# A change to a kernel

A Trainium2 kernel in raw Bass. Each change is traced through the code before it is run; then its result is given, and at the end why.

## The inputs

From the reference program:

~~~python
kernel_name = 'mk_dlrm_tower_d1_rec_r8_5b49fd'
~~~

The reference program's inputs, by name, type and shape:

~~~text
dense_ctx: float32 [512, 16]
ids: int32 [512, 32]
tbl_0: float32 [12500, 64]
tbl_1: float32 [125000, 64]
tbl_2: float32 [1000, 64]
tbl_3: float32 [12500, 64]
tbl_4: float32 [125000, 64]
tbl_5: float32 [1250, 64]
tbl_6: float32 [12500, 64]
tbl_7: float32 [1250, 64]
tbl_8: float32 [12500, 64]
tbl_9: float32 [125000, 64]
tbl_10: float32 [1250, 64]
tbl_11: float32 [1000, 64]
tbl_12: float32 [1000, 64]
tbl_13: float32 [1000, 64]
tbl_14: float32 [12500, 64]
tbl_15: float32 [1000, 64]
tbl_16: float32 [1250, 64]
tbl_17: float32 [1250, 64]
tbl_18: float32 [12500, 64]
tbl_19: float32 [1250, 64]
tbl_20: float32 [12500, 64]
tbl_21: float32 [1000, 64]
tbl_22: float32 [1250, 64]
tbl_23: float32 [1250, 64]
tbl_24: float32 [12500, 64]
tbl_25: float32 [1000, 64]
tbl_26: float32 [1000, 64]
tbl_27: float32 [1000, 64]
tbl_28: float32 [1250, 64]
tbl_29: float32 [1000, 64]
tbl_30: float32 [1000, 64]
tbl_31: float32 [1000, 64]
W_top1: float32 [272, 512]
b_top1: float32 [512]
W_top2: float32 [512, 256]
b_top2: float32 [256]
W_top3: float32 [256, 1]
L0_rec_W0: float32 [128, 1024]
L0_rec_b0: float32 [128]
L0_rec_W1: float32 [128, 2048]
L0_rec_b1: float32 [128]
L0_rec_W2: float32 [128, 2048]
L0_rec_b2: float32 [128]
~~~

## The kernel

This version passes the check below.

~~~python
from contextlib import ExitStack
import concourse.bass as bass
from concourse import mybir
FP32 = mybir.dt.float32
INT32 = mybir.dt.int32
ALU = mybir.AluOpType
ACT = mybir.ActivationFunctionType
B, NF, K = 512, 32, 64
C = 64
P = 128
Q = 32
DENSE = 16
BANK = 512
GROUPS = B // P
TILES = 8
SMP = 2 * TILES
STEPS = B // SMP
PAIRS = STEPS // 2
QUARTERS = 4
FQ = NF // QUARTERS
HF = NF // 2
D_COLS, L_COLS = 160, 128
X_AT = D_COLS + L_COLS
HALF = X_AT + HF
PROD = X_AT
BLOCKS = PROD // Q
ROW = 40
SHIFT = (0, 12, 24, 16)
SLOTS = 2 * D_COLS
A_COLS = L_COLS + HF
NS = NF + 2
GRAM = 2 * NF + 2
ONES = (0, NF + 1)
W_SEQUENCE = ("w1d",) * 4 + ("w0t",) * 3 + ("x0",) + ("w1h",) * 2 + ("v", "w0z", "x1", "w2c", "w2c", "x2", "d", "h0", "w2c", "x3") \
    + ("w0z",) * 3 + ("h1", "w2c", "ht")
PLACES = ("w1d", "w0t", "v", "w1h", "d", "w0z", "w2c", "x3")
IN_BANK = [what for what in W_SEQUENCE if what in PLACES]
W_BANKS = len(IN_BANK) - 1
BANK_OF = [sum(what in PLACES for what in W_SEQUENCE[:k]) for k in range(len(W_SEQUENCE))]
NTH = [W_SEQUENCE[:k].count(w) for k, w in enumerate(W_SEQUENCE)]
NSMALL = 9
NLATE = 6
Z0_CHUNKS = ((0, 6), (6, 11), (11, HF))
T_BY_ACT, T_BY_DVE = (0, 2, 4, 6, 7), (1, 3, 5)
NA, ND = len(T_BY_ACT), len(T_BY_DVE)
ARRIVAL = (2, 3, 0, 1)
LOOKUP_PAIRS = (GROUPS - 1) * QUARTERS // 2
HALF_B = B // 2
def dlrm_tower(nc, dense_ctx, ids, tables, W_top1, b_top1, W_top2, b_top2, W_top3,
               W0, b0, W1, b1, W2, b2, y_out):
    ctx = ExitStack()
    with ctx:
        def sb(name, shape, dt=FP32):
            return ctx.enter_context(nc.sbuf_tensor(name, shape, dt))
        def ps(name, shape):
            return ctx.enter_context(nc.psum_tensor(name, shape, FP32))
        def sem(name):
            return ctx.enter_context(nc.semaphore(name))
        X_flat = sb("X", [P, B // 2 * NF])
        X_fields = X_flat[:, :].rearrange("p (t f) -> p t f", f=NF)
        X_halves = X_flat[:, :].rearrange("p (u f) -> p u f", f=HF)
        G1_all = X_flat[:, :].rearrange("p (n y s) -> p n y s", n=STEPS, s=SMP)
        prod = sb("prod", [P, 2 * SMP * HALF])
        by_tile = [prod[:, :].rearrange("p (e t v c) -> p e t v c", e=2, v=2, c=HALF)[:, e] for e in range(2)]
        by_half = [p.rearrange("p t v c -> p (t v) c") for p in by_tile]
        fields = sb("fields", [P, 2, TILES // 2, GRAM])
        grams = sb("grams", [P, 4, GRAM])
        PT = sb("PT", [P, SMP * PROD])
        PT_blocks = PT[:, :].rearrange("p (t b r) -> p t b r", t=TILES, r=Q)
        T_flat = sb("T_sb", [P, SLOTS * SMP])
        T_slots = T_flat[:, :].rearrange("p (c s) -> p c s", s=SMP)
        G2_flat = sb("G2_sb", [P, HF * B])
        G2_sb = G2_flat[:, :].rearrange("p (y b) -> p y b", y=HF)
        G2_parts = sb("G2_parts", [P, 2, HF * SMP])
        E_q = sb("E_q", [P, FQ, K])
        H_sb = sb("H_sb", [P, 2 * BANK])
        H_T = sb("H_T", [P, TILES, C])
        W1d = sb("W1d", [P, NF, C])
        W1h = sb("W1h", [P, HF, C])
        W2c = sb("W2c", [P, HF, P])
        W0T = sb("W0T", [P, 2 * BLOCKS, C])
        W0z = sb("W0z", [P, NF, C])
        V_T = sb("V_T", [P, 4, P])
        kept = sb("kept", [P, STEPS, 4, NS])
        b1_all = sb("b1_all", [P, C])
        ident = sb("ident", [P, P])
        ids_0 = sb("ids_0", [P, NF], INT32)
        ids_g = sb("ids_g", [P, NF], INT32)
        Wt3 = sb("Wt3", [P, 2])
        dT = sb("dT", [P, B])
        b0_col = sb("b0_col", [P, 1])
        zb = sb("zb", [P, 3])
        zb64 = sb("zb64", [P, 3])
        bt1 = sb("bt1", [P, 4])
        bt2 = sb("bt2", [P, 2])
        E_0 = G2_flat[:, 0:NF * K].rearrange("p (z k) -> p z k", z=NF)
        W1_raw = G2_flat[:, 2048:4096].rearrange("p (i z) -> p i z", z=NF)
        W2_raw = G2_flat[:, 4096:6144].rearrange("p (i z) -> p i z", z=NF)
        W0_raw = G2_flat[:, 6144:7168].rearrange("p (i z) -> p i z", z=NF)
        W2_b1 = T_flat[:, 0:2048].rearrange("p (i z) -> p i z", z=NF)
        W0_sym = T_flat[0:C, 2048:2048 + 2 * PROD]
        d_raw = T_flat[:, 2624:2624 + GROUPS * DENSE].rearrange("p (g d) -> p g d", g=GROUPS)
        V_raw = T_flat[:, 2752:2752 + NF]
        Wt1 = prod[:, 0:1024].rearrange("p (a n) -> p a n", a=2)
        Wt2 = prod[:, 1024:2048].rearrange("p (a n) -> p a n", a=4)
        Wt1d = prod[:, 2048:2048 + P]
        zA = T_flat[:, 0:512]
        zB = T_flat[:, 512:1024]
        h1 = T_flat[:, 1024:3072].rearrange("p (m b) -> p m b", m=4)
        h2 = T_flat[:, 3072:4096].rearrange("p (m b) -> p m b", m=2)
        y_sb = T_flat[0:1, 4096:4608]
        z0_high = T_flat[0:C, 4608:5120]
        psT = ps("psT", [P, 4, BANK])
        psX = ps("psX", [P, 4, BANK])
        small_in, late_in = sem("small_in"), sem("late_in")
        b1_in = sem("b1_in")
        w0_in, w1_in, w2_in, d_in = sem("w0_in"), sem("w1_in"), sem("w2_in"), sem("d_in")
        d_spread = sem("d_spread")
        zeroed = sem("zeroed")
        v_products, v_raw = sem("v_products"), sem("v_raw")
        ids0_in, idsg_in = sem("ids0_in"), sem("idsg_in")
        identity = sem("identity")
        w0_sym = sem("w0_sym")
        zb_ready = sem("zb_ready")
        w_tr, w_evac = sem("w_tr"), sem("w_evac")
        first_rows = [sem(f"first_rows{q}") for q in range(QUARTERS)]
        rows_in = sem("rows_in")
        lookups_begun = sem("lookups_begun")
        x_tr = sem("x_tr")
        x_evac = [sem(f"x_evac{k}") for k in range(2)]
        px_ready, pt_ready = sem("px_ready"), sem("pt_ready")
        first_products, pt_first = sem("first_products"), sem("pt_first")
        h_ready, h_evac, h_tr, ht_ready = sem("h_ready"), sem("h_evac"), sem("h_tr"), sem("ht_ready")
        t_ready, t_free = sem("t_ready"), sem("t_free")
        t_by_act, t_by_dve, t_stored = sem("t_by_act"), sem("t_by_dve"), sem("t_stored")
        g0_ready, g0_evac, g0_kept = sem("g0_ready"), sem("g0_evac"), sem("g0_kept")
        g1_sent = sem("g1_sent")
        turns = sem("turns")
        g2_ready, g2_copied, g2_added = sem("g2_ready"), sem("g2_copied"), sem("g2_added")
        z0_ready, z1_ready, z2_ready = sem("z0_ready"), sem("z1_ready"), sem("z2_ready")
        za_evac, zb_evac, z0_evac = sem("za_evac"), sem("zb_evac"), sem("z0_evac")
        h1_ready, h1_evac = sem("h1_ready"), sem("h1_evac")
        h2_ready, h2_evac = sem("h2_ready"), sem("h2_evac")
        y_ready, y_evac, y_sent = sem("y_ready"), sem("y_evac"), sem("y_sent")
        block = ctx.enter_context(nc.Block())
        FIRST_X = [psX[:, 2, :], psX[:, 3, :], psX[:, 0, :], psT[:, IN_BANK.index("x3") % 4, :]]
        def x_copy(copy, odd, bank, first_tile, first_field):
            rows = bank[C * odd:C * odd + C].rearrange("p (a h s) -> p h s a", h=2, s=C)
            to = X_fields[:, bass.ds(first_tile, C), bass.ds(first_field + odd, FQ // 2, step=2)]
            for h in range(2):
                last = copy(to[C * h:C * h + C], rows[:, h])
            last.then_inc(x_evac[odd], 1)
        T_BANKS = [psT[:, 2:4], psX[:, 0:2], psT[:, 0:2], psX[:, 2:4], psT[:, 2:4], psX[:, 0:2], psT[:, 0:2], psT[:, 2:4]]
        Z0_BANKS = [psT[:, 2:4, 0:P], psX[:, 1:4:2, 0:P]]
        def t_copy(copy, t):
            return copy(T_slots[:, :, 2 * t:2 * t + 2], T_BANKS[t][:, :, 0:SLOTS].rearrange("p h c -> p c h"))
        @block.sync
        def _(sp):
            sp.dma_start(ids_0[:, :], ids[0:P, :]).then_inc(ids0_in, 16)
            sp.dma_start(W1_raw.rearrange("p i z -> p (i z)"), W1).then_inc(w1_in, 16)
            sp.dma_start(W0_raw.rearrange("p i z -> p (i z)"), W0).then_inc(w0_in, 16)
            sp.dma_start(W2_raw.rearrange("p i z -> p (i z)"), W2).then_inc(w2_in, 16)
            sp.dma_start(d_raw, dense_ctx.rearrange("(g p) d -> p g d", p=P)).then_inc(d_in, 16)
            sp.dma_start(b1_all[:, :], b1[0:C].unsqueeze(0).broadcast_to([P, C])).then_inc(b1_in, 16)
            sp.dma_start(b0_col[0:C, :], b0[0:C].unsqueeze(1)).then_inc(small_in, 16)
            for r in (slice(0, C), slice(C, P)):
                sp.dma_start(zb[r, 0:1], b0[C:P].unsqueeze(1)).then_inc(small_in, 16)
                sp.dma_start(zb[r, 1:2], b1[C:P].unsqueeze(1)).then_inc(small_in, 16)
            sp.dma_start(zb[:, 2:3], b2.unsqueeze(1)).then_inc(small_in, 16)
            sp.dma_start(Wt3[:, :], W_top3.rearrange("(a p) o -> p (a o)", p=P),
                         allow_slow_non_contiguous=True).then_inc(small_in, 16)
            sp.dma_start(bt1[:, :], b_top1.rearrange("(m p) -> p m", p=P),
                         allow_slow_non_contiguous=True).then_inc(small_in, 16)
            sp.dma_start(bt2[:, :], b_top2.rearrange("(m p) -> p m", p=P),
                         allow_slow_non_contiguous=True).then_inc(small_in, 16)
            sp.sem_inc(t_free, 1)
            sp.sem_inc(g0_kept, 1)
            sp.wait_ge(w_evac, W_BANKS)
            for m in range(1, 4):
                sp.dma_start(dT[Q * m:Q * m + DENSE, :], dT[0:DENSE, :]).then_inc(d_spread, 16)
            def keep(n):
                sp.wait_ge(g0_evac, n + 1)
                for j in range(4):
                    r, i = slice(Q * j, Q * j + Q), j % 2
                    sp.dma_start(kept[r, bass.ds(n, 1), :, i:i + NF + 1],
                                 grams[r, :, (NF + 1) * i:(NF + 1) * (i + 1)].unsqueeze(1)).then_inc(g0_kept, 16)
                sp.wait_ge(t_stored, n + 1)
                for v in range(2):
                    first = SMP * (D_COLS * v + L_COLS)
                    sp.dma_start(X_flat[C * v:C * v + C, bass.ds(n * (HF * SMP), HF * SMP)],
                                 T_flat[0:C, first:first + HF * SMP]).then_inc(g1_sent, 16)
                sp.wait_ge(g1_sent, 32 * (n + 1))
                sp.sem_inc(t_free, 1)
            with sp.Fori(0, STEPS - 1) as n:
                keep(n)
            sp.dma_start(Wt1, W_top1[0:2 * P, :].rearrange("(a p) n -> p a n", p=P)).then_inc(late_in, 16)
            for m in range(4):
                sp.dma_start(Wt1d[Q * m:Q * m + DENSE, :],
                             W_top1[2 * P:2 * P + DENSE, P * m:P * m + P]).then_inc(late_in, 16)
            sp.dma_start(Wt2, W_top2.rearrange("(a p) n -> p a n", p=P)).then_inc(late_in, 16)
            keep(STEPS - 1)
            sp.wait_ge(y_evac, 1)
            sp.dma_start(y_out.rearrange("b o -> o b"), y_sb).then_inc(y_sent, 16)
            sp.wait_ge(y_sent, 16)
        @block.gpsimd
        def _(pool):
            nc.gpsimd.memset(ident[:, :], 0.0).then_inc(identity, 1)
            pool.wait_ge(identity, 1)
            nc.gpsimd.affine_select(out=ident[:, :], in_=ident[:, :], compare_op=ALU.not_equal, fill=1.0,
                                    base=0, pattern=[[-1, P]], channel_multiplier=1).then_inc(identity, 1)
            pool.wait_ge(ids0_in, 16)
            for q in ARRIVAL:
                for z in range(FQ * q, FQ * q + FQ):
                    nc.gpsimd.indirect_dma_start(
                        out=E_0[:, z, :], out_offset=None, in_=tables[z],
                        in_offset=bass.IndirectOffsetOnAxis(ap=ids_0[:, z:z + 1], axis=0),
                    ).then_inc(first_rows[q], 16)
            def lookups(g, q):
                if q == 0:
                    pool.wait_ge(x_tr, QUARTERS * g)
                    pool.sem_inc(lookups_begun, 1)
                    pool.dma_start(ids_g[:, :], ids[bass.ds(g * P, P), :]).then_inc(idsg_in, 16)
                    pool.wait_ge(idsg_in, 16 * g)
                else:
                    pool.wait_ge(x_tr, QUARTERS * g + q)
                pool.sem_inc(lookups_begun, 1)
                for z in range(FQ * q, FQ * q + FQ):
                    nc.gpsimd.indirect_dma_start(
                        out=E_q[:, z - FQ * q, :], out_offset=None, in_=tables[z],
                        in_offset=bass.IndirectOffsetOnAxis(ap=ids_g[:, z:z + 1], axis=0),
                    ).then_inc(rows_in, 16)
            with pool.Fori(1, GROUPS) as g:
                for q in range(QUARTERS):
                    lookups(g, q)
        @block.tensor
        def _(pe):
            mm = nc.tensor.matmul
            def transposed_to(out, rows, first, eye):
                n = rows.shape[1]
                return mm(out[first:first + n], rows, eye, start=True, stop=True, tile_position=(0, first))
            def x_transposes(rows, bank):
                for a in range(FQ // 2):
                    last = nc.tensor.transpose(bank[:, P * a:P * a + P],
                                               rows[:, 2 * a:2 * a + 2, :].rearrange("s f k -> s (f k)"),
                                               ident[:, :])
                last.then_inc(x_tr, 1)
            def weight_bank(what, k, bank):
                if what == "w1d":
                    for zz in range(8):
                        for part in range(2):
                            last = transposed_to(bank[:, C * zz:C * zz + C], W1_raw[:, 0:C, 8 * k + zz], C * part,
                                                 ident[:, 0:C])
                if what == "w1h":
                    for zz in range(8):
                        for part in range(2):
                            last = transposed_to(bank[:, C * zz:C * zz + C], W1_raw[:, 0:C, HF * part + 8 * k + zz],
                                                 C * part, ident[:, C:P])
                if what == "w0t":
                    for b in range(8 * k, min(8 * k + 8, 2 * BLOCKS)):
                        for q in range(4):
                            last = transposed_to(bank[:, C * (b % 8):C * (b % 8) + C],
                                                 W0_sym[:, Q * b:Q * b + Q], Q * q, ident[0:C, 0:C])
                if what == "w0z":
                    for yy in range(8):
                        for j in range(4):
                            last = transposed_to(bank[:, C * yy:C * yy + C], W0_raw[:, :, 8 * k + yy], Q * j,
                                                 ident[:, C:P])
                if what == "v":
                    for j in range(4):
                        last = transposed_to(bank[:, 0:P], V_raw, Q * j, ident[:, :])
                if what == "d":
                    for g in range(GROUPS):
                        last = nc.tensor.transpose(bank[0:DENSE, P * g:P * g + P], d_raw[:, g, :], ident[:, :])
                if what == "w2c":
                    for a in range(4):
                        for part in range(2):
                            last = transposed_to(bank[:, P * a:P * a + P], W2_raw[:, 0:C, HF * part + 4 * k + a],
                                                 C * part, ident[:, :])
                last.then_inc(w_tr, 1)
            def h_part(blk, v, start, stop):
                for q in range(4):
                    r = slice(Q * q, Q * q + Q)
                    last = mm(psX[C * v:C * v + C, q, 0:TILES * Q], W0T[r, BLOCKS * v + blk, :],
                              PT_blocks[r, :, BLOCKS * v + blk, :],
                              start=start, stop=stop, tile_position=(Q * q, C * v))
                return last
            def h_first(early):
                if early:
                    for evac in x_evac:
                        pe.wait_ge(evac, 3)
                pe.wait_ge(pt_first, 2 if early else 4)
                squares, crosses = range(D_COLS // Q), range(D_COLS // Q, BLOCKS)
                low, high = (crosses, squares) if early else (squares, crosses)
                for i in range(len(squares)):
                    for v, blocks in enumerate((low, high)):
                        if i < len(blocks):
                            last = h_part(blocks[i], v, early and i == 0, not early and i == len(blocks) - 1)
                if not early:
                    last.then_inc(h_ready, 1)
            def bank_free(slot):
                if slot >= 4:
                    before = IN_BANK[:slot - 3]
                    pe.wait_ge(w_evac, sum(what != "x3" for what in before))
                    if "x3" in before:
                        for evac in x_evac:
                            pe.wait_ge(evac, QUARTERS)
            def prologue():
                pe.wait_ge(identity, 2)
                for place, what in enumerate(W_SEQUENCE):
                    slot = BANK_OF[place]
                    if what == "h0":
                        h_first(True)
                    elif what == "h1":
                        h_first(False)
                    elif what == "ht":
                        h_transposes(0)
                    elif what[0] == "x":
                        i = int(what[1])
                        q = ARRIVAL[i]
                        if what == "x3":
                            bank_free(slot)
                        pe.wait_ge(first_rows[q], 16 * FQ)
                        x_transposes(E_0[:, FQ * q:FQ * q + FQ, :], FIRST_X[i])
                    else:
                        bank_free(slot)
                        needs, value = {"w1d": (w1_in, 16), "w1h": (w1_in, 16), "w0t": (w0_sym, 1), "w0z": (w0_in, 16),
                                        "v": (v_raw, 1), "d": (d_in, 16), "w2c": (w2_in, 16)}[what]
                        pe.wait_ge(needs, value)
                        weight_bank(what, NTH[place], psT[:, slot % 4, :])
            def h_matmuls(m):
                pe.wait_ge(pt_ready, m + 1)
                pe.sem_inc(turns, 1)
                for blk in range(BLOCKS):
                    for q in range(4):
                        r = slice(Q * q, Q * q + Q)
                        for v in range(2):
                            last = mm(psX[C * v:C * v + C, q, 0:TILES * Q], W0T[r, BLOCKS * v + blk, :],
                                      PT_blocks[r, :, BLOCKS * v + blk, :],
                                      start=(blk == 0), stop=(blk == BLOCKS - 1), tile_position=(Q * q, C * v))
                last.then_inc(h_ready, 1)
            def h_transposes(m):
                pe.wait_ge(h_evac, m + 1)
                pe.sem_inc(turns, 1)
                for t in range(TILES):
                    for v in range(2):
                        r = slice(C * v, C * v + C)
                        last = nc.tensor.transpose(psX[:, v, C * t:C * t + C], H_sb[r, P * t:P * t + P], ident[r, r],
                                                   tile_position=(C * v, 0))
                last.then_inc(h_tr, 1)
            def g0_matmuls(m, e):
                for pair in range(TILES // 2):
                    q, g = pair // 2, pair % 2
                    for h in range(2):
                        x = fields[C * h:C * h + C, e, pair, :]
                        last = mm(psX[C * g:C * g + C, 2 + h, GRAM * q:GRAM * (q + 1)], x[:, 1:1 + 2 * NF], x,
                                  start=True, stop=True, tile_position=(C * h, C * g))
                last.then_inc(g0_ready, 1)
            def t_matmuls(n, e):
                for t in range(TILES):
                    if t == 2:
                        pe.wait_ge(g2_copied, n + 1)
                    if t == 3:
                        pe.wait_ge(g0_evac, n + 1)
                    if t == 4:
                        pe.wait_ge(t_by_act, NA * n + 1)
                    if t == 5:
                        pe.wait_ge(t_by_dve, ND * n + 1)
                    if t in (6, 7):
                        pe.wait_ge(t_by_act, NA * n + t - 4)
                    pe.sem_inc(turns, 1)
                    for h in range(2):
                        r = slice(C * h, C * h + C)
                        weights = H_T[r, t, :]
                        out = T_BANKS[t][:, h, 0:SLOTS]
                        mm(out[0:C].rearrange("p (v c) -> p v c", v=2)[:, :, 0:A_COLS], weights,
                           by_tile[e][r, t, :, D_COLS:D_COLS + A_COLS], start=True, stop=True,
                           tile_position=(C * h, 0))
                        last = mm(out[C:P], weights, by_tile[e][r, t, :, 0:D_COLS], start=True, stop=True,
                                  tile_position=(C * h, C))
                    last.then_inc(t_ready, 1)
            def g2_matmuls(n, first, last_k):
                if first == 0:
                    pe.wait_ge(t_by_act, NA * (n + 1))
                    pe.wait_ge(t_by_dve, ND * (n + 1))
                    pe.sem_inc(t_stored, 1)
                low, high = slice(0, C), slice(C, P)
                cross = T_slots[low, :, :].rearrange("p (v c) s -> p v c s", v=2)[:, :, 0:L_COLS, :]
                for k in range(first, last_k):
                    start, stop = k == 0, k == HF - 1
                    mm(psT[low, 0, 0:HF * SMP], W1d[low, HF + k, :],
                       cross.rearrange("p v (z y) s -> p v z y s", y=HF)[:, :, :, k, :],
                       start=start, stop=stop, tile_position=(0, 0))
                    row = D_COLS * (k // 8) + HF * (k % 8)
                    mm(psT[high, 0, 0:HF * SMP], W1d[low, k, :], T_flat[low, SMP * row:SMP * (row + HF)],
                       start=start, stop=stop, tile_position=(0, C))
                    a, i = k // 4, k % 4
                    for v in range(2):
                        out = psT[C * v:C * v + C, 1, 0:HF * SMP]
                        row = D_COLS * v + ROW * i + SHIFT[a]
                        last = mm(out[:, SMP * 4 * a:], W1d[high, HF * v + k, :],
                                  T_flat[high, SMP * (row + 4 * a):SMP * (row + HF)],
                                  start=start, stop=stop and not a, tile_position=(C, C * v), skip_group_check=True)
                    if a:
                        for v in range(2):
                            out = psT[C * v:C * v + C, 1, 0:HF * SMP]
                            at = D_COLS * v + k
                            rows = T_flat[high, SMP * D_COLS * v:SMP * D_COLS * (v + 1)]\
                                .rearrange("p (i w s) -> p i w s", i=4, s=SMP)
                            if a == 1:
                                moving = rows[:, :, k, :]
                            else:
                                moving = rows[:, :, k:k + SHIFT[1] * (a - 1) + 1:SHIFT[1], :]\
                                    .rearrange("p i b s -> p b i s")
                            last = mm(out[:, 0:SMP * 4 * a], W1d[high, HF * v + k, :], moving,
                                      start=False, stop=stop, tile_position=(C, C * v), skip_group_check=True)
                if last_k == HF:
                    last.then_inc(g2_ready, 1)
            def tower_in_turn(n):
                turn = pe.snap(n % 2)
                with pe.If(turn < 1):
                    g0_matmuls(n, 0)
                    t_matmuls(n, 0)
                with pe.Else():
                    g0_matmuls(n, 1)
                    t_matmuls(n, 1)
            def step(n, lookups):
                pe.wait_ge(t_by_dve, ND * (n + 1))
                h_matmuls(n + 1)
                g2_matmuls(n, 0, 4)
                h_transposes(n + 1)
                if lookups:
                    pe.wait_ge(rows_in, 16 * FQ * (n + 1))
                    x_transposes(E_q, psX[:, 3, :])
                g2_matmuls(n, 4, HF)
                if lookups:
                    for evac in x_evac:
                        pe.wait_ge(evac, QUARTERS + n + 1)
                pe.wait_ge(px_ready, n + 2)
                pe.wait_ge(ht_ready, n + 2)
                tower_in_turn(n + 1)
            prologue()
            pe.wait_ge(w_evac, W_BANKS)
            pe.wait_ge(px_ready, 1)
            pe.wait_ge(ht_ready, 1)
            g0_matmuls(0, 0)
            t_matmuls(0, 0)
            with pe.Fori(0, 2 * LOOKUP_PAIRS) as n:
                step(n, True)
            with pe.Fori(2 * LOOKUP_PAIRS, STEPS - 1) as n:
                step(n, False)
            pe.wait_ge(t_by_dve, ND * STEPS)
            pe.wait_ge(g2_added, 2 + STEPS // 2)
            def z2(half):
                bank = psX[:, 0, 0:HALF_B]
                for y in range(HF):
                    mm(bank, W2c[:, y, :], G2_sb[:, y, HALF_B * half:HALF_B * (half + 1)], start=(y == 0), stop=False)
                n0 = STEPS // 2 * half
                for j in range(4):
                    last = mm(bank.rearrange("p (n q j h) -> p n q j h", q=2, j=4, h=2)[:, :, :, j, :],
                              V_T[:, j, :],
                              kept[:, n0:n0 + STEPS // 2, :, ONES[j % 2]].rearrange("p n (q h) -> p n q h", h=2),
                              start=False, stop=(j == 3))
                last.then_inc(z2_ready, 1)
            def z0(chunk):
                for y in range(*Z0_CHUNKS[chunk]):
                    for j in range(4):
                        r = slice(Q * j, Q * j + Q)
                        for v in range(2):
                            last = mm(Z0_BANKS[j // 2][C * v:C * v + C, j % 2].rearrange("p (n c) -> p n c", c=4),
                                      W0z[r, HF * v + y, :], kept[r, :, :, 1 + HF * v + y],
                                      start=(y == 0), stop=(y == HF - 1), tile_position=(Q * j, C * v))
                return last
            pe.wait_ge(g0_kept, 16 * 4 * STEPS // 2 + 1)
            z2(0)
            pe.wait_ge(t_by_act, NA * STEPS)
            pe.wait_ge(g0_kept, 16 * 4 * STEPS + 1)
            z0(0)
            g2_matmuls(STEPS - 1, 0, HF)
            z0(1)
            pe.wait_ge(g1_sent, 32 * STEPS)
            for y in range(HF):
                for half in range(2):
                    n0 = STEPS // 2 * half
                    last = mm(psX[C * half:C * half + C, 2, 0:HALF_B].rearrange("p (n s) -> p n s", s=SMP),
                              W1h[:, y, :], G1_all[:, n0:n0 + STEPS // 2, y, :],
                              start=(y == 0), stop=(y == HF - 1), tile_position=(0, C * half))
            last.then_inc(z1_ready, 1)
            z0(2).then_inc(z0_ready, 1)
            pe.wait_ge(g2_added, 2 + STEPS)
            pe.wait_ge(zb_evac, 1)
            z2(1)
            pe.wait_ge(late_in, 16 * NLATE)
            pe.wait_ge(d_spread, 16 * 3)
            pe.wait_ge(za_evac, 4)
            pe.wait_ge(g2_copied, STEPS + 1)
            for m in range(4):
                r = slice(Q * m, Q * m + DENSE)
                mm(psT[:, m, :], Wt1d[r, :], dT[r, :], start=True, stop=False, tile_position=(Q * m, 0))
            for m in range(4):
                mm(psT[:, m, :], Wt1[:, 0, P * m:P * m + P], zA, start=False, stop=False)
            pe.wait_ge(zb_evac, 2)
            for m in range(4):
                cols = slice(P * m, P * m + P)
                mm(psT[:, m, :], Wt1[:, 1, cols], zB, start=False, stop=True).then_inc(h1_ready, 1)
            for a in range(4):
                pe.wait_ge(h1_evac, a + 1)
                for m in range(2):
                    last = mm(psX[:, m, :], Wt2[:, a, P * m:P * m + P], h1[:, a, :],
                              start=(a == 0), stop=(a == 3))
                    if a == 3:
                        last.then_inc(h2_ready, 1)
            for a in range(2):
                pe.wait_ge(h2_evac, a + 1)
                last = mm(psX[0:1, 2, :], Wt3[:, a:a + 1], h2[:, a, :], start=(a == 0), stop=(a == 1))
            last.then_inc(y_ready, 1)
        @block.scalar
        def _(act):
            copy = nc.scalar.copy
            def weight_copy(what, k, bank):
                if what == "w1d":
                    last = copy(W1d[:, 8 * k:8 * k + 8, :], bank.rearrange("p (z o) -> p z o", o=C))
                if what == "w1h":
                    last = copy(W1h[:, 8 * k:8 * k + 8, :], bank.rearrange("p (z o) -> p z o", o=C))
                if what == "w0t":
                    n = min(8, 2 * BLOCKS - 8 * k)
                    last = copy(W0T[:, 8 * k:8 * k + n, :], bank[:, 0:C * n].rearrange("p (z o) -> p z o", o=C))
                if what == "w0z":
                    last = copy(W0z[:, 8 * k:8 * k + 8, :], bank.rearrange("p (z o) -> p z o", o=C))
                if what == "v":
                    act.wait_ge(zeroed, 1)
                    for j in range(4):
                        r = slice(Q * j, Q * j + Q)
                        last = copy(V_T[r, j, :], bank[r, 0:P])
                if what == "d":
                    for g in range(GROUPS):
                        cols = slice(P * g, P * g + P)
                        last = copy(dT[0:DENSE, cols].rearrange("d (n t h) -> d h n t", h=2, t=TILES),
                                    bank[0:DENSE, cols].rearrange("d (h n t) -> d h n t", h=2, t=TILES))
                if what == "w2c":
                    last = copy(W2c[:, 4 * k:4 * k + 4, :], bank.rearrange("p (y o) -> p y o", o=P))
                last.then_inc(w_evac, 1)
            def h_copy(m):
                act.wait_ge(h_ready, m + 1)
                nc.scalar.activation(H_sb[:, :].rearrange("p (t q r) -> p q t r", t=TILES, r=Q),
                                     psX[:, :, 0:TILES * Q].rearrange("p q (t r) -> p q t r", r=Q), ACT.Identity,
                                     bias=b0_col[:, :]).then_inc(h_evac, 1)
            def g0_copy(m):
                act.wait_ge(g0_ready, m + 1)
                act.wait_ge(g0_kept, 16 * 4 * m + 1)
                copy(grams[:, :, :].rearrange("p (q h) c -> p h q c", h=2),
                     psX[:, 2:4, 0:2 * GRAM].rearrange("p h (q c) -> p h q c", q=2)).then_inc(g0_evac, 1)
            def t_copies(n, pairs=T_BY_ACT):
                act.wait_ge(t_free, n + 1)
                for t in pairs:
                    act.wait_ge(t_ready, TILES * n + t + 1)
                    t_copy(copy, t).then_inc(t_by_act if t in T_BY_ACT else t_by_dve, 1)
            def g2_copy(n):
                act.wait_ge(g2_ready, n + 1)
                act.wait_ge(g2_added, n + 2)
                copy(G2_parts[:, :, :], psT[:, 0:2, 0:HF * SMP]).then_inc(g2_copied, 1)
            def step(n, lookups):
                h_copy(n + 1)
                if lookups:
                    first_tile = act.snap((n // QUARTERS) * C + C)
                    first_field = act.snap((n % QUARTERS) * FQ)
                    act.wait_ge(x_tr, QUARTERS + n + 1)
                    for odd in range(2):
                        x_copy(copy, odd, psX[:, 3, :], first_tile, first_field)
                g2_copy(n)
                g0_copy(n + 1)
                t_copies(n + 1)
            for place, what in enumerate(W_SEQUENCE):
                if what == "h1":
                    act.wait_ge(small_in, 16 * NSMALL)
                    h_copy(0)
                elif what in ("h0", "ht"):
                    continue
                elif what[0] == "x":
                    i = int(what[1])
                    act.wait_ge(x_tr, i + 1)
                    x_copy(copy, 1, FIRST_X[i], 0, FQ * ARRIVAL[i])
                else:
                    slot = BANK_OF[place]
                    act.wait_ge(w_tr, sum(w != "x3" for w in IN_BANK[:slot + 1]))
                    weight_copy(what, NTH[place], psT[:, slot % 4, :])
            act.sem_inc(g2_copied, 1)
            g0_copy(0)
            t_copies(0, range(TILES))
            with act.Fori(0, 2 * LOOKUP_PAIRS) as n:
                step(n, True)
            with act.Fori(2 * LOOKUP_PAIRS, STEPS - 1) as n:
                step(n, False)
            act.wait_ge(zb_ready, 1)
            act.wait_ge(z2_ready, 1)
            act.wait_ge(g2_ready, STEPS)
            act.wait_ge(g1_sent, 32 * STEPS)
            g2_copy(STEPS - 1)
            def zb_copy(half):
                nc.scalar.activation(zB[:, HALF_B * half:HALF_B * (half + 1)], psX[:, 0, 0:HALF_B], ACT.Identity,
                                     bias=zb64[:, 2:3]).then_inc(zb_evac, 1)
            zb_copy(0)
            act.wait_ge(z1_ready, 1)
            for half in range(2):
                r = slice(C * half, C * half + C)
                nc.scalar.activation(zA[C:P, HALF_B * half:HALF_B * (half + 1)], psX[r, 2, 0:HALF_B], ACT.Identity,
                                     bias=zb64[r, 1:2]).then_inc(za_evac, 1)
            act.wait_ge(z0_ready, 1)
            for i in range(2):
                nc.scalar.activation(z0_high[:, 2 * P * i:2 * P * (i + 1)].rearrange("p (j c) -> p j c", j=2),
                                     Z0_BANKS[i][C:P], ACT.Identity, bias=zb64[C:P, 0:1]).then_inc(z0_evac, 1)
            act.wait_ge(z2_ready, 2)
            zb_copy(1)
            for m in range(4):
                act.wait_ge(h1_ready, m + 1)
                nc.scalar.activation(h1[:, m, :], psT[:, m, :], ACT.Relu, bias=bt1[:, m:m + 1]).then_inc(h1_evac, 1)
            for m in range(2):
                act.wait_ge(h2_ready, m + 1)
                nc.scalar.activation(h2[:, m, :], psX[:, m, :], ACT.Relu, bias=bt2[:, m:m + 1]).then_inc(h2_evac, 1)
            act.wait_ge(y_ready, 1)
            copy(y_sb.rearrange("o (g h u) -> o g h u", g=GROUPS, h=2),
                 psX[0:1, 2, :].rearrange("o (g u h) -> o g h u", g=GROUPS, h=2)).then_inc(y_evac, 1)
        @block.vector
        def _(dve):
            tt = nc.vector.tensor_tensor
            cp = nc.vector.tensor_copy
            nc.vector.memset(b0_col[C:P, :], 0.0)
            nc.vector.memset(kept[:, :, :, 0:NS:NS - 1], 0.0)
            nc.vector.memset(V_T[:, :, :], 0.0).then_inc(zeroed, 1)
            nc.vector.memset(fields[:, :, :, 0:GRAM:GRAM - 1], 1.0)
            dve.wait_ge(w0_in, 16)
            w0 = W0_raw[0:C, :, :]
            def sym(out, z0, nz, y0, ny):
                return tt(out, w0[:, z0:z0 + nz, y0:y0 + ny],
                          w0[:, y0:y0 + ny, z0:z0 + nz].rearrange("p y z -> p z y"), ALU.add)
            for v in range(2):
                squares = W0_sym[:, PROD * v:PROD * v + D_COLS].rearrange("p (i w) -> p i w", w=ROW)
                for a in range(4):
                    z0 = HF * v + 4 * a
                    at = SHIFT[a] + 4 * a
                    cp(squares[:, :, at:at + 4], w0[:, z0:z0 + 4, z0:z0 + 4])
                    if a < 3:
                        sym(squares[:, :, at + 4:SHIFT[a] + HF], z0, 4, z0 + 4, HF - 4 * a - 4)
                last = sym(W0_sym[:, PROD * v + D_COLS:PROD * (v + 1)].rearrange("p (z y) -> p z y", y=HF),
                           8 * v, 8, HF, HF)
            last.then_inc(w0_sym, 1)
            dve.wait_ge(w2_in, 16)
            dve.wait_ge(b1_in, 16)
            tt(W2_b1, W2_raw, b1_all[:, :].unsqueeze(2).broadcast_to([P, C, NF]), ALU.mult).then_inc(v_products, 1)
            dve.wait_ge(v_products, 1)
            nc.vector.tensor_reduce(V_raw, W2_b1.rearrange("p i z -> p z i"), mybir.AxisListType.X, ALU.add)\
                .then_inc(v_raw, 1)
            dve.wait_ge(small_in, 16 * NSMALL)
            nc.vector.tensor_scalar_mul(zb64[:, :], zb[:, :], float(K)).then_inc(zb_ready, 1)
            def times(out, x, z0, nz, y0, ny):
                shape = [P, x.shape[1], nz, ny]
                return tt(out, x[:, :, z0:z0 + nz].unsqueeze(3).broadcast_to(shape),
                          x[:, :, y0:y0 + ny].unsqueeze(2).broadcast_to(shape), ALU.mult)
            def cross(e, first_tile, v, y0, ny):
                x = X_fields[:, bass.ds(first_tile, TILES), :]
                out = by_tile[e][:, :, v, D_COLS:X_AT].rearrange("p t (z y) -> p t z y", y=HF)
                return times(out[:, :, :, y0:y0 + ny], x, 8 * v, 8, HF + y0, ny)
            def square(e, a, x, out, y0, ny):
                rows = out.rearrange("p u (i w) -> p u i w", w=ROW)
                return times(rows[:, :, :, SHIFT[a] + y0:SHIFT[a] + y0 + ny], x, 4 * a, 4, y0, ny)
            def x_of(e, first_tile):
                cp(fields[:, e, :, 1:1 + 2 * NF],
                   X_fields[:, bass.ds(first_tile, TILES), :].rearrange("p (pair i) f -> p pair (i f)", i=2))
                return cp(by_half[e][:, :, X_AT:HALF], X_halves[:, bass.ds(2 * first_tile, SMP), :])
            def products(e, first_tile):
                x = X_halves[:, bass.ds(2 * first_tile, SMP), :]
                for a in range(4):
                    square(e, a, x, by_half[e][:, :, 0:D_COLS], 4 * a, HF - 4 * a)
                for v in range(2):
                    cross(e, first_tile, v, 0, HF)
                x_of(e, first_tile).then_inc(px_ready, 1)
            def ht_sum(m):
                dve.wait_ge(h_tr, m + 1)
                nc.vector.tensor_reduce(H_T[:, :, :], psX[:, 0:2, :].rearrange("p v (t o) -> p t o v", o=C),
                                        mybir.AxisListType.X, ALU.add).then_inc(ht_ready, 1)
            def t_copies(n):
                dve.wait_ge(t_free, n + 1)
                for t in T_BY_DVE:
                    dve.wait_ge(t_ready, TILES * n + t + 1)
                    t_copy(cp, t).then_inc(t_by_dve, 1)
            def transposes(e):
                return nc.vector.transpose(PT[:, :].rearrange("p (u c) -> p u c", c=PROD),
                                           by_half[e][:, :, 0:PROD])
            def first_transposes(v, first, last):
                return nc.vector.transpose(PT[:, :].rearrange("p (t v c) -> p t v c", v=2, c=PROD)[:, :, v, first:last],
                                           by_tile[0][:, :, v, first:last])
            def quarter_products(e, q):
                v, odd = q // 2, q % 2
                x = X_fields[:, TILES * e:TILES * e + TILES, HF * v:HF * v + HF]
                out = by_tile[e][:, :, v, 0:D_COLS]
                for a in range(4):
                    y0, y1 = max(4 * a, 8 * odd), 8 * odd + 8
                    if y0 < y1:
                        last = square(e, a, x, out, y0, y1 - y0)
                return last if v else cross(e, TILES * e, odd, 0, HF)
            for i, q in enumerate(ARRIVAL):
                dve.wait_ge(x_tr, i + 1)
                x_copy(cp, 0, FIRST_X[i], 0, FQ * q)
                for evac in x_evac:
                    dve.wait_ge(evac, i + 1)
                v, odd = q // 2, q % 2
                quarter_products(0, q).then_inc(first_products, 1)
                dve.wait_ge(first_products, i + 1)
                if odd:
                    first_transposes(v, 0, D_COLS).then_inc(pt_first, 1)
                if v == 0:
                    first_transposes(odd, D_COLS, PROD).then_inc(pt_first, 1)
                if i == QUARTERS - 1:
                    x_of(0, 0).then_inc(px_ready, 1)
                quarter_products(1, q)
            dve.sem_inc(pt_ready, 1)
            dve.sem_inc(g2_added, 2)
            x_of(1, TILES).then_inc(px_ready, 1)
            ht_sum(0)
            dve.wait_ge(px_ready, 2)
            dve.wait_ge(h_ready, 1)
            transposes(1).then_inc(pt_ready, 1)
            def add(n):
                dve.wait_ge(g2_copied, n + 2)
                part = G2_parts[:, :, :].rearrange("p k (y s) -> p k y s", s=SMP)
                tt(G2_sb[:, :, bass.ds(n * SMP, SMP)], part[:, 0], part[:, 1], ALU.add).then_inc(g2_added, 1)
            def step(n, e, quarters):
                if quarters is not None:
                    for evac in x_evac:
                        dve.wait_ge(evac, quarters)
                dve.wait_ge(t_ready, TILES * (n + 1))
                products(e, dve.snap((n + 2) * TILES))
                ht_sum(n + 1)
                dve.wait_ge(px_ready, n + 3)
                dve.wait_ge(h_ready, n + 2)
                transposes(e).then_inc(pt_ready, 1)
                add(n)
                t_copies(n + 1)
            with dve.Fori(0, LOOKUP_PAIRS) as r:
                for e in range(2):
                    step(2 * r + e, e, dve.snap(((r + 1) // QUARTERS) * QUARTERS + QUARTERS))
            for evac in x_evac:
                dve.wait_ge(evac, QUARTERS * GROUPS)
            with dve.Fori(LOOKUP_PAIRS, PAIRS - 1) as r:
                for e in range(2):
                    step(2 * r + e, e, None)
            ht_sum(STEPS - 1)
            add(STEPS - 2)
            t_copies(STEPS - 1)
            add(STEPS - 1)
            dve.wait_ge(z0_ready, 1)
            for i in range(2):
                dve.wait_ge(z0_evac, i + 1)
                tt(zA[0:C, :].rearrange("p (u j h) -> p j u h", j=4, h=2)[:, 2 * i:2 * i + 2],
                   Z0_BANKS[i][0:C].rearrange("p j (u h) -> p j u h", h=2),
                   z0_high.rearrange("p (j u h) -> p j u h", j=4, h=2)[:, 2 * i:2 * i + 2],
                   ALU.add).then_inc(za_evac, 1)
_TABLES = [f"tbl_{f}" for f in range(NF)]
_INS = ["dense_ctx", "ids", *_TABLES, "W_top1", "b_top1", "W_top2", "b_top2", "W_top3",
        "L0_rec_W0", "L0_rec_b0", "L0_rec_W1", "L0_rec_b1", "L0_rec_W2", "L0_rec_b2"]
def kernel(**inputs):
    import numpy as _np
    import concourse.bacc as _bacc
    from concourse import mybir as _mybir
    from concourse.bass_utils import run_bass_kernel_spmd as _run
    nc = _bacc.Bacc("TRN2", target_bir_lowering=False, num_devices=1)
    arrays, aps = {}, {}
    for name in _INS:
        a = _np.ascontiguousarray(inputs[name])
        arrays[f"in_{name}"] = a
        aps[name] = nc.dram_tensor(f"in_{name}", a.shape, _mybir.dt.from_np(a.dtype), kind="ExternalInput").ap()
    y = nc.dram_tensor("y", [B, 1], _mybir.dt.float32, kind="ExternalOutput").ap()
    dlrm_tower(nc, aps["dense_ctx"], aps["ids"], [aps[t] for t in _TABLES],
               aps["W_top1"], aps["b_top1"], aps["W_top2"], aps["b_top2"], aps["W_top3"],
               aps["L0_rec_W0"], aps["L0_rec_b0"], aps["L0_rec_W1"], aps["L0_rec_b1"],
               aps["L0_rec_W2"], aps["L0_rec_b2"], y)
    r = _run(nc, [arrays], core_ids=[0])
    return r.results[0]["y"]
~~~

## The check

Each version is built for the chip and then run in the instruction-level simulator with its race detector on. The run must end, and the outputs must be finite and agree with the reference within bounds. A version can fail by a data race, a semaphore race, a deadlock, NaN or inf, wrong values, a read of memory that it has not written, or a refusal by the build. The simulator fills memory that was never written with NaN and refuses most reads of bytes that still belong to an earlier tile.

## Change 1, to the kernel above

~~~diff
--- before.py
+++ after.py
@@ -240,9 +240,11 @@
                 return mm(out[first:first + n], rows, eye, start=True, stop=True, tile_position=(0, first))
             def x_transposes(rows, bank):
                 for a in range(FQ // 2):
-                    last = nc.tensor.transpose(bank[:, P * a:P * a + P],
-                                               rows[:, 2 * a:2 * a + 2, :].rearrange("s f k -> s (f k)"),
-                                               ident[:, :])
+                    for h in range(2):
+                        r = slice(C * h, C * h + C)
+                        last = nc.tensor.transpose(bank[:, P * a + C * h:P * a + C * h + C],
+                                                   rows[r, 2 * a:2 * a + 2, :].rearrange("s f k -> s (f k)"),
+                                                   ident[r, r], tile_position=(C * h, 0))
                 last.then_inc(x_tr, 1)
             def weight_bank(what, k, bank):
                 if what == "w1d":
@@ -430,6 +432,7 @@
                 h_transposes(n + 1)
                 if lookups:
                     pe.wait_ge(rows_in, 16 * FQ * (n + 1))
+                    pe.sem_inc(turns, 1)
                     x_transposes(E_q, psX[:, 3, :])
                 g2_matmuls(n, 4, HF)
                 if lookups:
~~~

### Trace

1. The hunks.
- Hunk 1, `x_transposes`: each of the four 128×128 transposes becomes two, `h` = 0, 1. Each reads `rows[r, ...]` and `ident[r, r]` on 64 partitions, writes 64 columns of `bank` and carries `tile_position=(C * h, 0)`. It touches `E_0`, `E_q`, `ident`, the banks `FIRST_X[i]` and `psX[:, 3, :]`, and `x_tr`.
- Hunk 2, `step` on TensorE: `pe.sem_inc(turns, 1)` is added after the `rows_in` wait.

2. Shapes and operands. `rows[r, 2a:2a+2, :]` rearranged is [64, 128]: 64 samples, 2 fields × K = 64. Its transpose is [128, 64]. The output `bank[:, P*a + C*h : P*a + C*h + C]` is 128 partitions × 64 fp32 columns. `ident[r, r]` is [64, 64] and starts at partition 64h, as does the data. The row position 64h equals that start partition, and the column position 0 equals the output's start partition. Inputs lie in SBUF and the output in PSUM, so the operands are legal.

3. Values. The trips write these columns:
- a=0, h=0: 0–63, samples 0–63.
- a=0, h=1: 64–127, samples 64–127.
- a=2, h=0: 256–319.
- a=3, h=1: 448–511, the end of the 512-column bank.

The old transpose put sample s in column 128a + s; the new one puts sample 64h + s' in 128a + 64h + s', the same place. `x_copy` reads `"p (a h s) -> p h s a", h=2, s=C` and finds the layout it expects. The diagonal blocks of `ident` are 64×64 identities, written by `memset` and `affine_select` and awaited by `pe.wait_ge(identity, 2)`.

4. Written bits. Each transpose is a single overwrite of its own columns. A later one clears bits over the bank but leaves data, and nothing accumulates onto these columns. The eight outputs are disjoint and cover the bank, so `x_copy` reads no unwritten byte.

5. Input waits and `x_tr`. `first_rows[q] >= 16 * FQ` = 128 and `rows_in >= 128 * (n + 1)` still precede the reads. `last.then_inc(x_tr, 1)` fires once per call, so the counts are unchanged: 4 after the prologue, 16 after n = 11. The Trainium skill, "TensorE: Matmul & The Clock Gate", states that matmuls start and end in program order, so an increment on the last tile covers the earlier ones.

6. Do the two halves of one `a` collide in PSUM? The h=0 transpose uses array rows 0–63 and the h=1 transpose rows 64–127: different row tiles. Both write the same `bank` on partitions 0–127, so all four quadrants are shared, and only the columns differ. They are issued back to back with no wait between them. The skill page cited in step 5 says matmuls on different row groups run concurrently, a few nanoseconds apart in start; ending in order does not remove the overlap. The Trainium skill, "PSUM — Partial Sum Buffer", states that different row tiles cannot access one bank at the same time, that software must synchronise them, and that two such writes into one bank × quadrant raise the collision error. Disjoint columns do not help, since the guard is by bank and quadrant.

7. The passing code separates exactly this. `h_transposes` has the same row-tiled form but writes `psX[:, v, ...]`, one bank per row tile. `g0_matmuls` sends row tile h to bank `2 + h`, `t_matmuls` to `T_BANKS[t][:, h]`, and `h_part` row tile q to bank q. The new loop has no such split: seven changes of row tile per call land in one bank.

8. First occurrence. The prologue reaches `"x0"` after four `w1d` and three `w0t` banks, and calls `x_transposes(E_0[:, 16:24, :], FIRST_X[0])` with `FIRST_X[0] = psX[:, 2, :]`. There a=0, h=0 and a=0, h=1 both write bank 2 unordered. This happens on every schedule and repeats at `x1`–`x3` and at n = 0…11 in `psX[:, 3, :]`.

9. Hunk 2. `turns` is never waited on anywhere, so the extra increment can neither satisfy nor starve a wait. It is a sequencer instruction, which the PSUM page says is no completion signal. It stands before the loop, not between h=0 and h=1, and the prologue calls have none. Whatever it separates from `h_matmuls`' row tile 96 in bank 3, it leaves step 6 open.

10. Weighing. Shapes, values, coverage and semaphore counts hold, and no build rule appears broken. The one fault is the pair of writes from different row tiles into one PSUM bank, certain at the `x0` transposes. The forecast is a PSUM bank conflict reported as a data race.

Verdict before the run: it fails with a data race (chance of passing: 10 in 100).

### Result

The version failed with a data race.

~~~text
PsumBankConflict: PSUM bank conflict (core 0): PE WRITE(psX) and the earlier PE WRITE(psX) both use PSUM bank 6, partitions 0-31, and nothing orders them: the earlier instruction is PE instruction #137 and engine PE is only synchronized with PE instructions through #48. PSUM collision: two Tensor Engine matmuls from different row tiles (stationary operands at SBUF partitions 0 and 64, tiling mode 64x128) write the same PSUM bank quadrant (partitions 0-127 and 0-127) without ordering. The PE array runs different row tiles of one tiling mode concurrently; on trn2 this is NRT error 1004 (PSUM_COLLISION) at 4 or more fp32 columns per matmul and silently wrong sums at 1-2 columns.
Prior Instruction I-533 :  PE Matmult wait:S[first_rows2]>=128 out=[dt.float32@psX_set+1024:[[2048, 128], [1, 64]]] in=[dt.float32@ident_set:[[128, 64], [1, 64]], dt.float32@G2_sb_set+1024:[[8192, 64], [1, 128]]] start_tensor_calc=True stop_tensor_calc=True is_transpose=True tile_size=(64, 128) tile_position=(0, 0) 
Current Instruction I-534 :  PE Matmult out=[dt.float32@psX_set+1088:[[2048, 128], [1, 64]]] in=[dt.float32@ident_set+8256:[[128, 64], [1, 64]], dt.float32@G2_sb_set+525312:[[8192, 64], [1, 128]]] start_tensor_calc=True stop_tensor_calc=True is_transpose=True tile_size=(64, 128) tile_position=(64, 0) 
~~~

## Trying a fix

Step 6, placed at `x0` by step 8: I-533 and I-534 are a=0, h=0 and h=1, columns 0 and 64 of `psX[:, 2, :]`. A repair must group the transposes by row tile and make TensorE await the first group's completion.

~~~diff
--- before.py
+++ after.py
@@ -128,4 +128,5 @@
         lookups_begun = sem("lookups_begun")
         x_tr = sem("x_tr")
+        x_half = sem("x_half")
         x_evac = [sem(f"x_evac{k}") for k in range(2)]
         px_ready, pt_ready = sem("px_ready"), sem("pt_ready")
@@ -239,11 +240,15 @@
                 n = rows.shape[1]
                 return mm(out[first:first + n], rows, eye, start=True, stop=True, tile_position=(0, first))
-            def x_transposes(rows, bank):
-                for a in range(FQ // 2):
-                    for h in range(2):
-                        r = slice(C * h, C * h + C)
+            def x_transposes(rows, bank, call):
+                for h in range(2):
+                    r = slice(C * h, C * h + C)
+                    for a in range(FQ // 2):
                         last = nc.tensor.transpose(bank[:, P * a + C * h:P * a + C * h + C],
                                                    rows[r, 2 * a:2 * a + 2, :].rearrange("s f k -> s (f k)"),
                                                    ident[r, r], tile_position=(C * h, 0))
+                    if h == 0:
+                        last.then_inc(x_half, 1)
+                        pe.wait_ge(x_half, call)
+                        pe.sem_inc(turns, 1)
                 last.then_inc(x_tr, 1)
             def weight_bank(what, k, bank):
@@ -323,5 +328,5 @@
                             bank_free(slot)
                         pe.wait_ge(first_rows[q], 16 * FQ)
-                        x_transposes(E_0[:, FQ * q:FQ * q + FQ, :], FIRST_X[i])
+                        x_transposes(E_0[:, FQ * q:FQ * q + FQ, :], FIRST_X[i], i + 1)
                     else:
                         bank_free(slot)
@@ -434,5 +439,5 @@
                     pe.wait_ge(rows_in, 16 * FQ * (n + 1))
                     pe.sem_inc(turns, 1)
-                    x_transposes(E_q, psX[:, 3, :])
+                    x_transposes(E_q, psX[:, 3, :], QUARTERS + n + 1)
                 g2_matmuls(n, 4, HF)
                 if lookups:
~~~

All four h=0 transposes finish before any h=1 transpose starts, in every call. `x_half` rises once per call, so its waits are 1 to 4 in the prologue and 5 to 16 for n = 0 to 11; `x_tr` keeps its counts. Neighbouring uses of these banks already pass through evacuation waits. The risks are one more semaphore, a register-valued wait on TensorE's own increment, and an unseen conflict behind the first; all look small. Chance of passing: 88 in 100.

The patched version passed the check.

The pass confirms that the row-tile order clears the conflict and that the `x_half` counts and waits hold; the patched version was not run on a chip. The patch cures the fault. It gives up the overlap of h=0 and h=1 within a call. A bank per row tile, as in `h_transposes`, would also keep the two row tiles apart and would keep the overlap, so it is too strong to say before the patch that a repair must group the transposes and wait. Neither the new `pe.sem_inc(turns, 1)` nor hunk 2's was tested alone, so neither is proven necessary.

## Why change 1 failed

The rule comes from the Trainium skill, "PSUM — Partial Sum Buffer": different row tiles must not write one bank × quadrant at once, whatever the columns. Before the change, each transpose in `x_transposes` used all 128 rows of the array, so no call wrote its bank from two row tiles.

A chip would be harmed: at 64 fp32 columns per matmul, that page gives error 1004 (not run).

The trace in hindsight. The forecast was right. Step 6 decided it, and step 8 placed the first occurrence at the `x0` transposes. The failing run settles step 2 and the closing "no build rule appears broken": the version built and ran. It stopped at `x0`, so it did not test steps 3 to 5. The patched version keeps the output columns, the input waits and the `x_tr` counts, and its pass supports those steps. Step 9 left open what the added `turns` increment separates. The patched version keeps that line, so its pass does not settle the question.

To carry over. When a matmul or transpose is split into tiles with different row positions in `tile_position`, write down the PSUM bank and quadrants of each output, and what orders the writes of different row tiles. Disjoint columns do not separate them; where two row tiles of one tiling mode share a bank × quadrant, their writes need an order or a separation: for example, one of them moves to another bank, or the later write waits for the earlier matmul to complete.
